# A change to a kernel

A Trainium2 kernel in raw Bass. Each change is traced through the code before it is run; then its result is given, and at the end why.

## The inputs

From the reference program:

~~~python
kernel_name = 'mk_sandwich_d1_jaxref_r4_0d2776'
~~~

The reference program's inputs, by name, type and shape:

~~~text
L0_attn_hidden_states: float32 [1, 2048, 1024]
L0_attn_Wq: float32 [1024, 1024]
L0_attn_Wk: float32 [1024, 1024]
L0_attn_Wv: float32 [1024, 1024]
L0_attn_Wo: float32 [1024, 1024]
L0_ffn_gate_codes: int32 [2752, 1024]
L0_ffn_gate_scales: float32 [2752, 16]
L0_ffn_up_codes: int32 [2752, 1024]
L0_ffn_up_scales: float32 [2752, 16]
L0_ffn_down_codes: int32 [1024, 2752]
L0_ffn_down_scales: float32 [1024, 43]
~~~

## The kernel

This version passes the check below. Parts that the changes do not touch are left out, as marked.

~~~python
from contextlib import ExitStack
import numpy as np
import concourse.bass as bass
from concourse import mybir
from concourse.alu_op_type import AluOpType as ALU
F32 = mybir.dt.float32
F16 = mybir.dt.float16
BF16 = mybir.dt.bfloat16
I32 = mybir.dt.int32
U32 = mybir.dt.uint32
ACT = mybir.ActivationFunctionType
AX_X = mybir.AxisListType.X
P = 128
S = 2048
E = 1024
HEADS = 16
D = E // HEADS
HALF = D // 2
I = 2752
BLOCK = 64
ST = S // P
KT = E // P
CH = 512
SC = S // CH
GW = 2 * P
NG = -(-I // GW)
IP = NG * GW
UNITS = KT * GW // CH
EPS = 1e-5
H_SCALE = 2.0 ** 10
W_SCALE = 2.0 ** 14
QKV_DOWN = 2.0 ** -20
P_SCALE = 2.0 ** 15
MASKED = -(2.0 ** 100)
# ... lines 35 to 38 left out
ZERO_CODE = 7
def nf4_line(i, j):
    a, b = np.float32(NF4[i]), np.float32(NF4[j])
    slope = np.float32(np.float64(b) - np.float64(a)) if j > i else np.float32(0.31)
    for k in sorted(range(-60, 61), key=abs):
        d = np.float32(slope + np.float32(k) * np.spacing(slope))
        e0 = np.float32(np.float64(a) - (i - ZERO_CODE) * np.float64(d))
        for m in sorted(range(-8, 9), key=abs):
            e = np.float32(e0 + np.float32(m) * np.spacing(e0))
            if all(np.float32(np.float64(c - ZERO_CODE) * np.float64(d) + np.float64(e)) == v
                   for c, v in ((i, a), (j, b))):
                return float(d), float(e)
    raise ValueError("no such line")
BELOW = [nf4_line(0, 0), nf4_line(1, 2), nf4_line(3, 4), nf4_line(5, 6)]
ABOVE = [nf4_line(8, 9), nf4_line(10, 11), nf4_line(12, 13), nf4_line(14, 15)]
class Signal:
    def __init__(self, sem, credit=0):
        self.sem, self.credit = sem, credit
    def done(self, item):
        return item + 1 + self.credit
    def room(self, item):
        return item + 1
class Loads:
    def __init__(self, sems, n=1):
        self.sems, self.n = sems, n
    def done(self, use):
        return (use + 1) * (16 * self.n)
class Step:
    def __init__(self, u, turn=None):
        self.u, self.turn = u, turn
    def has(self, k, n):
        return self.turn is not None or 0 <= self.u + k < n
    def item(self, k):
        return self.u + k if self.turn is None else self.turn * 2 + (self.u + k)
    def use(self, k):
        return (self.u + k) // 2 if self.turn is None else self.turn + (self.u + k) // 2
    def slot(self, k):
        return (self.u + k) % 2
def pipeline(eng, step, before, after, n):
    lo = after + after % 2
    hi = n - before - before % 2
    for s in range(-before, lo):
        step(Step(s))
    with eng.Fori(0, (hi - lo) // 2) as turn:
        for u in range(2):
            step(Step(lo + u, turn))
    for s in range(hi, n + after):
        step(Step(s))
class Count:
    def __init__(self, sem, base=0):
        self.sem, self.at = sem, base
    def one(self):
        self.at = self.at + 1
        return 1
def build(nc, x, wq, wk, wv, wo, cos, sin, codes, scales, scales_flat, out):
    ctx = ExitStack()
    with ctx:
        def sb(name, shape, dt, c=ctx):
            return c.enter_context(nc.sbuf_tensor(name, shape, dt))
        def ps(name, shape, dt, c):
            return c.enter_context(nc.psum_tensor(name, shape, dt))
        def sem(name):
            return ctx.enter_context(nc.semaphore(name))
        def signal(name, credit=0):
            return Signal(sem(name), credit)
        def loads(name, slots=1, n=1):
            return Loads([sem(f"{name}{i}") for i in range(slots)], n)
        qk_dram = nc.dram_tensor("qk_pairs", (2, HEADS, 2, D, S), F16, kind="Internal").ap()
        x1_dram = nc.dram_tensor("x1_rows", (S, E), F32, kind="Internal").ap()
        region1 = sb("region1", [P, 2 * KT * S], F16)
        region2 = sb("region2", [P, 2 * KT * S], F16)
        hT = region1[:, :].rearrange("p (a k s) -> p a k s", a=2, k=KT)
        o_rows = region1[:, :].bitcast(F32).rearrange("p (t e) -> p t e", t=ST)
        y_rows = region1[:, :].bitcast(F32).rearrange("p (t e) -> p t e", t=ST)
        wv_f32 = region2[:, 0:2 * KT * E].bitcast(F32).rearrange("p (k n) -> p k n", k=KT)
        v_rows = region2[:, :].rearrange("p (t h c) -> p t h c", t=ST, h=HEADS)
        xnT = region2[:, :].rearrange("p (a k s) -> p a k s", a=2, k=KT)
        absmax = sb("absmax", [P, 8], F32)
        allmax = sb("allmax", [P, 8], F32)
        p2 = sb("p2", [P, 8], F32)
        wfac = sb("wfac", [P, 8], F32)
        coef = sb("coef", [P, 8], F32)
        minus_half = sb("minus_half", [P, 1], F32)
        eps = sb("eps", [P, 1], F32)
        c04 = ctx.enter_context(ExitStack())
        ident = sb("ident", [P, P], F32, c04)
        ident_bf = sb("ident_bf", [P, P], BF16, c04)
        mask_f32 = sb("mask_f32", [P, P], F32, c04)
        mask_bf = sb("mask_bf", [P, P], BF16, c04)
        sums = sb("sums", [P, ST, HEADS, SC], F32, c04)
        Q_, K_, O_, V_, G_, U_, D_ = range(7)
        def col(t, n):
            return t[:, n:n + 1]
        def powers(v, chain, a, b):
            v.tensor_scalar(p2[:, a:b], allmax[:, a:b], 2.0 ** -60, 2.0 ** 60, ALU.max, ALU.min).then_inc(chain.sem, chain.one())
            v.wait_ge(chain.sem, chain.at)
            v.tensor_single_scalar(p2[:, a:b].bitcast(U32), p2[:, a:b].bitcast(U32), 0x7F800000,
                                              ALU.bitwise_and).then_inc(chain.sem, chain.one())
            v.wait_ge(chain.sem, chain.at)
            v.reciprocal(wfac[:, a:b], p2[:, a:b]).then_inc(chain.sem, chain.one())
            v.wait_ge(chain.sem, chain.at)
            v.tensor_scalar(wfac[:, a:b], wfac[:, a:b], W_SCALE, None, ALU.mult).then_inc(chain.sem, chain.one())
            v.wait_ge(chain.sem, chain.at)
        def product(v, chain, n, cols, factor):
            v.tensor_scalar(col(coef, n), col(p2, cols[0]), factor, None, ALU.mult).then_inc(chain.sem, chain.one())
            for c in cols[1:]:
                v.wait_ge(chain.sem, chain.at)
                v.tensor_scalar(col(coef, n), col(coef, n), col(p2, c), None, ALU.mult).then_inc(chain.sem, chain.one())
        c01 = ctx.enter_context(ExitStack())
        wv_pair = sb("wv_pair", [P, 2, KT, E], F16, c01)
        c0 = ctx.enter_context(ExitStack())
        flat = sb("flat", [P, 3, I * E // BLOCK // P], F32, c0)
        vmax = sb("vmax", [P, KT], F32, c0)
        d_wv = loads("d_wv", KT)
        d_flat = loads("d_flat", 1, 3)
        s_c0 = sem("s_c0")
        s_max0 = signal("s_max0")
        s_all0 = signal("s_all0")
        s_id = signal("s_id")
        s_fac0 = signal("s_fac0")
        s_wvhi = signal("s_wvhi")
        with nc.Block() as block:
            @block.sync
            def _(sp):
                wv_v = wv.rearrange("(k p) n -> p k n", p=P)
                for m in range(3):
                    sp.dma_start(flat[:, m, :], scales_flat[m]).then_inc(d_flat.sems[0], 16)
                for k in range(KT):
                    sp.dma_start(wv_f32[:, k, :], wv_v[:, k, :]).then_inc(d_wv.sems[k], 16)
            @block.gpsimd
            def _(pool):
                pool.memset(ident[:, :], 0.0).then_inc(s_id.sem, 1)
                pool.memset(mask_f32[:, :], 0.0).then_inc(s_id.sem, 1)
                pool.memset(minus_half[:, :], -0.5).then_inc(s_id.sem, 1)
                pool.memset(eps[:, :], EPS).then_inc(s_id.sem, 1)
                pool.wait_ge(s_id.sem, s_id.done(3))
                pool.affine_select(out=ident[:, :], in_=ident[:, :], compare_op=ALU.not_equal, fill=1.0,
                                   base=0, pattern=[[-1, P]], channel_multiplier=1).then_inc(s_id.sem, 1)
                pool.affine_select(out=mask_f32[:, :], in_=mask_f32[:, :], compare_op=ALU.is_ge, fill=MASKED,
                                   base=0, pattern=[[-1, P]], channel_multiplier=1).then_inc(s_id.sem, 1)
                pool.wait_ge(s_max0.sem, s_max0.done(0))
                pool.partition_all_reduce(allmax[:, V_:D_ + 1], absmax[:, V_:D_ + 1], P,
                                          bass.bass_isa.ReduceOp.max).then_inc(s_all0.sem, 1)
            @block.vector
            def _(v):
                chain = Count(s_c0)
                v.memset(sums[:, :, :, :], 0.0).then_inc(chain.sem, chain.one())
                v.wait_ge(s_id.sem, s_id.done(5))
                v.tensor_copy(ident_bf[:, :], ident[:, :]).then_inc(chain.sem, chain.one())
                v.tensor_copy(mask_bf[:, :], mask_f32[:, :]).then_inc(chain.sem, chain.one())
                v.wait_ge(d_flat.sems[0], d_flat.done(0))
                for m, c in enumerate((G_, U_, D_)):
                    v.tensor_reduce(col(absmax, c), flat[:, m, :], AX_X, ALU.max,
                                               apply_absolute_value=True).then_inc(chain.sem, chain.one())
                for k in range(KT):
                    v.wait_ge(d_wv.sems[k], d_wv.done(0))
                    v.tensor_reduce(col(vmax, k), wv_f32[:, k, :], AX_X, ALU.max,
                                               apply_absolute_value=True).then_inc(chain.sem, chain.one())
                v.wait_ge(chain.sem, chain.at)
                v.tensor_reduce(col(absmax, V_), vmax[:, :], AX_X, ALU.max).then_inc(s_max0.sem, 1)
                v.wait_ge(s_all0.sem, s_all0.done(0))
                powers(v, chain, V_, D_ + 1)
                product(v, chain, 2, [G_], 2.0 ** -24)
                product(v, chain, 4, [G_, U_, D_], 2.0 ** -7)
                v.wait_ge(chain.sem, chain.at)
                v.tensor_scalar(col(coef, 3), col(wfac, G_), 2.0 ** -45, None,
                                ALU.mult).then_inc(s_fac0.sem, 1)
                for k in range(KT):
                    v.wait_ge(s_wvhi.sem, s_wvhi.done(k))
                    v.scalar_tensor_tensor(out=wv_pair[:, 1, k, :], in0=wv_f32[:, k, :], scalar=col(wfac, V_),
                                           in1=wv_pair[:, 0, k, :], op0=ALU.mult, op1=ALU.subtract)
            @block.scalar
            def _(a):
                a.wait_ge(s_fac0.sem, s_fac0.done(0))
                for k in range(KT):
                    a.activation(wv_pair[:, 0, k, :], wv_f32[:, k, :], ACT.Copy,
                                 scale=col(wfac, V_)).then_inc(s_wvhi.sem, 1)
        c0.close()
        def layernorm_stats(v, chain, parts, st, variance):
            for n, part in enumerate(parts):
                v.bn_stats(st[:, 6 * n:6 * n + 6], part).then_inc(chain.sem, chain.one())
            v.wait_ge(chain.sem, chain.at)
            v.sem_inc(chain.sem, chain.one())
            v.bn_aggr(st[:, 12:14], st[:, 0:12]).then_inc(variance.sem, 1)
        def inverse_root(pool, st, own, root, i):
            pool.tensor_tensor(st[:, 13:14], st[:, 13:14], eps[:, :], ALU.add).then_inc(own.sem, 1)
            pool.wait_ge(own.sem, own.done(i))
            pool.tensor_tensor(st[:, 14:15], st[:, 13:14], minus_half[:, :], ALU.pow).then_inc(root.sem, 1)
        c1 = ctx.enter_context(ExitStack())
        xt = sb("xt", [P, 2, E], F32, c1)
        ht = sb("ht", [P, 2, E], F32, c1)
        wst = sb("wst", [P, 2, 3, CH], F32, c1)
        wmax = sb("wmax", [P, 3, ST], F32, c1)
        st1 = sb("st1", [P, 2, 16], F32, c1)
        tp = ps("tp1", [P, 2, KT, P], F32, c1)
        vp = ps("vp", [P, 2, 2, CH], F32, c1)
        d_x = loads("d_x", 2)
        d_ws = loads("d_ws", 2, 3)
        s_c1 = sem("s_c1")
        s_h = signal("s_h", 2)
        s_wm = signal("s_wm", 2)
        s_T1 = signal("s_T1", 2)
        s_thi = signal("s_thi")
        s_tlo = signal("s_tlo", 2)
        s_V = signal("s_V")
        s_vhi = signal("s_vhi")
        s_vlo = signal("s_vlo", 2)
        s_var1 = signal("s_var1")
        s_eps1 = signal("s_eps1")
        s_root1 = signal("s_root1")
        s_fac1 = signal("s_fac1")
        s_all1 = signal("s_all1")
        CHAIN1 = 4
        with nc.Block() as block:
            w_parts = [w.rearrange("r (b n) -> (r b) n", n=CH).rearrange("(i p) n -> i p n", p=P)
                       for w in (wq.rearrange("t p n -> (t p) n"), wk.rearrange("t p n -> (t p) n"), wo)]
            x_tiles = x.rearrange("(t p) e -> t p e", p=P)
            @block.sync
            def _(sp):
                def step(i, it, u):
                    sp.wait_ge(s_h.sem, s_h.room(i))
                    sp.dma_start(xt[:, u, :], x_tiles[bass.ds(i, 1)].rearrange("a p e -> p (a e)")
                                 ).then_inc(d_x.sems[u], 16)
                    sp.wait_ge(s_wm.sem, s_wm.room(i))
                    for m in range(3):
                        sp.dma_start(wst[:, u, m, :], w_parts[m][bass.ds(i, 1)].rearrange("a p e -> p (a e)")
                                     ).then_inc(d_ws.sems[u], 16)
                with sp.Fori(0, ST // 2) as it:
                    for u in range(2):
                        step(it * 2 + u, it, u)
            @block.tensor
            def _(pe):
                pe.sem_inc(s_T1.sem, s_T1.credit)
                def transposes(i, u):
                    pe.wait_ge(s_h.sem, s_h.done(i))
                    pe.wait_ge(s_tlo.sem, s_tlo.room(i))
                    for k in range(KT):
                        mm = pe.transpose(tp[:, u, k, :], ht[:, u, k * P:(k + 1) * P], ident[:, :])
                    mm.then_inc(s_T1.sem, 1)
                def project(i, u):
                    pe.wait_ge(s_tlo.sem, s_tlo.done(i))
                    pe.wait_ge(s_vlo.sem, s_vlo.room(i))
                    for n in range(2):
                        for k in range(KT):
                            for a, b in ((0, 0), (0, 1), (1, 0)):
                                mm = pe.matmul(vp[:, u, n, :], hT[:, a, k, bass.ds(i * P, P)],
                                               wv_pair[:, b, k, n * CH:(n + 1) * CH],
                                               start=(k == 0 and a == b), stop=(k == KT - 1 and a == 1))
                    mm.then_inc(s_V.sem, 1)
                transposes(0, 0)
                with pe.Fori(0, ST // 2 - 1) as it:
                    for u in range(2):
                        transposes(it * 2 + u + 1, 1 - u)
                        project(it * 2 + u, u)
                transposes(ST - 1, 1)
                project(ST - 2, 0)
                project(ST - 1, 1)
            @block.scalar
            def _(a):
                def hi(i, u):
                    a.wait_ge(s_T1.sem, s_T1.done(i))
                    a.activation(hT[:, 0, :, bass.ds(i * P, P)], tp[:, u, :, :], ACT.Copy).then_inc(s_thi.sem, 1)
                def v_hi(i, u):
                    a.wait_ge(s_V.sem, s_V.done(i))
                    a.activation(v_rows[:, bass.ds(i, 1), :, 0:D].rearrange("p a h d -> p (a h) d"),
                                 vp[:, u, :, :].rearrange("p n (h d) -> p (n h) d", d=D), ACT.Copy,
                                 scale=QKV_DOWN).then_inc(s_vhi.sem, 1)
                hi(0, 0)
                with a.Fori(0, ST // 2 - 1) as it:
                    for u in range(2):
                        hi(it * 2 + u + 1, 1 - u)
                        v_hi(it * 2 + u, u)
                hi(ST - 1, 1)
                v_hi(ST - 2, 0)
                v_hi(ST - 1, 1)
            @block.vector
            def _(v):
                for s in (s_h, s_wm, s_tlo, s_vlo):
                    v.sem_inc(s.sem, s.credit)
                def rows(i, it, u):
                    chain = Count(s_c1, i * CHAIN1)
                    v.wait_ge(d_x.sems[u], d_x.done(it))
                    layernorm_stats(v, chain, (xt[:, u, 0:CH], xt[:, u, CH:E]), st1[:, u, :], s_var1)
                    v.wait_ge(d_ws.sems[u], d_ws.done(it))
                    for m in range(3):
                        mx = v.tensor_reduce(wmax[:, m, bass.ds(i, 1)], wst[:, u, m, :], AX_X, ALU.max,
                                             apply_absolute_value=True)
                    mx.then_inc(s_wm.sem, 1)
                    v.wait_ge(s_root1.sem, s_root1.done(i))
                    v.tensor_scalar(st1[:, u, 14:15], st1[:, u, 14:15], H_SCALE, None, ALU.mult).then_inc(chain.sem, chain.one())
                    v.wait_ge(chain.sem, chain.at)
                    v.wait_ge(s_T1.sem, s_T1.room(i))
                    v.tensor_scalar(ht[:, u, :], xt[:, u, :], st1[:, u, 12:13], st1[:, u, 14:15],
                                    ALU.subtract, ALU.mult).then_inc(s_h.sem, 1)
                def lo(i, u):
                    v.wait_ge(s_thi.sem, s_thi.done(i))
                    v.tensor_tensor(hT[:, 1, :, bass.ds(i * P, P)], tp[:, u, :, :],
                                    hT[:, 0, :, bass.ds(i * P, P)], ALU.subtract).then_inc(s_tlo.sem, 1)
                def v_lo(i, u):
                    v.wait_ge(s_vhi.sem, s_vhi.done(i))
                    v.scalar_tensor_tensor(
                        out=v_rows[:, bass.ds(i, 1), :, D:2 * D].rearrange("p a h d -> p (a h) d"),
                        in0=vp[:, u, :, :].rearrange("p n (h d) -> p (n h) d", d=D), scalar=QKV_DOWN,
                        in1=v_rows[:, bass.ds(i, 1), :, 0:D].rearrange("p a h d -> p (a h) d"),
                        op0=ALU.mult, op1=ALU.subtract).then_inc(s_vlo.sem, 1)
                rows(0, 0, 0)
                rows(1, 0, 1)
                lo(0, 0)
                with v.Fori(0, ST // 2 - 1) as it:
                    for u in range(2):
                        rows(it * 2 + u + 2, it + 1, u)
                        lo(it * 2 + u + 1, 1 - u)
                        v_lo(it * 2 + u, u)
                lo(ST - 1, 1)
                v_lo(ST - 2, 0)
                v_lo(ST - 1, 1)
                chain = Count(s_c1, ST * CHAIN1)
                v.wait_ge(s_wm.sem, s_wm.done(ST - 1))
                v.tensor_reduce(absmax[:, 0:3], wmax[:, :, :], AX_X, ALU.max).then_inc(s_fac1.sem, 1)
                v.wait_ge(s_all1.sem, s_all1.done(0))
                powers(v, chain, Q_, O_ + 1)
                product(v, chain, 0, [Q_, K_], 2.0 ** -11)
                product(v, chain, 1, [V_, O_], 2.0 ** -18)
                v.wait_ge(chain.sem, chain.at)
            @block.gpsimd
            def _(pool):
                with pool.Fori(0, ST // 2) as it:
                    for u in range(2):
                        pool.wait_ge(s_var1.sem, s_var1.done(it * 2 + u))
                        inverse_root(pool, st1[:, u, :], s_eps1, s_root1, it * 2 + u)
                pool.wait_ge(s_fac1.sem, s_fac1.done(0))
                pool.partition_all_reduce(allmax[:, 0:3], absmax[:, 0:3], P,
                                          bass.bass_isa.ReduceOp.max).then_inc(s_all1.sem, 1)
        c1.close()
        c01.close()
        c2 = ctx.enter_context(ExitStack())
        cos_sb = sb("cos_sb", [P, S], F32, c2)
        sin_sb = sb("sin_sb", [P, S], F32, c2)
        wt = sb("wt", [P, 2, KT, P], F32, c2)
        wt_pair = sb("wt_pair", [P, 2, 2, KT, P], F16, c2)
        swap = sb("swap", [P, 2, CH], F32, c2)
        rot = sb("rot", [P, 2, 2, CH], F32, c2)
        r_pair = sb("r_pair", [P, 2, 2, S], F16, c2)
        pq = ps("pq", [P, SC, CH], F32, c2)
        d_tab = loads("d_tab", 1, 2)
        d_wt = loads("d_wt", 2)
        d_qk = loads("d_qk", 2, 8)
        s_wthi = signal("s_wthi")
        s_wtlo = signal("s_wtlo", 2)
        s_pq = signal("s_pq", 2 * SC)
        s_sw = signal("s_sw")
        s_t1 = signal("s_t1", SC)
        s_t2 = signal("s_t2", 2)
        s_r = signal("s_r")
        s_rhi = signal("s_rhi", 2)
        s_rlo = signal("s_rlo", 2)
        JT = 2 * KT
        with nc.Block() as block:
            @block.sync
            def _(sp):
                for u in range(2):
                    sp.sem_inc(d_qk.sems[u], 16 * 8)
                def load(t, u):
                    sp.wait_ge(s_wtlo.sem, s_wtlo.room(t * 2 + u))
                    w = (wq, wk)[u]
                    sp.dma_start(wt[:, u, :, :], w[bass.ds(t, 1)].rearrange("a p (k c) -> p (a k) c", c=P)
                                 ).then_inc(d_wt.sems[u], 16)
                def store(t, u):
                    sp.wait_ge(s_rlo.sem, s_rlo.done((t * 2 + u) * SC + SC - 1))
                    for part in range(2):
                        for odd in range(2):
                            for h in range(2):
                                r0 = (odd * 2 + h) * HALF
                                sp.dma_start(
                                    qk_dram[u, bass.ds(t * 2 + h, 1), part, odd * HALF:(odd + 1) * HALF, :]
                                    .rearrange("a r s -> (a r) s"),
                                    r_pair[r0:r0 + HALF, u, part, :]).then_inc(d_qk.sems[u], 16)
                load(0, 0)
                sp.dma_start(cos_sb[:, :], cos).then_inc(d_tab.sems[0], 16)
                sp.dma_start(sin_sb[:, :], sin).then_inc(d_tab.sems[0], 16)
                load(0, 1)
                with sp.Fori(0, KT - 1) as t:
                    for u in range(2):
                        load(t + 1, u)
                        store(t, u)
                for u in range(2):
                    store(KT - 1, u)
                for u in range(2):
                    sp.wait_ge(d_qk.sems[u], d_qk.done(KT))
            @block.tensor
            def _(pe):
                pe.sem_inc(s_pq.sem, s_pq.credit)
                with pe.Fori(0, KT) as t:
                    for u in range(2):
                        j = t * 2 + u
                        pe.wait_ge(s_wtlo.sem, s_wtlo.done(j))
                        for c in range(SC):
                            pe.wait_ge(s_t1.sem, s_t1.room(j * SC + c))
                            for k in range(KT):
                                for a, b in ((0, 0), (0, 1), (1, 0)):
                                    mm = pe.matmul(pq[:, c, :], wt_pair[:, u, a, k, :],
                                                   hT[:, b, k, c * CH:(c + 1) * CH],
                                                   start=(k == 0 and a == b), stop=(k == KT - 1 and a == 1))
                            mm.then_inc(s_pq.sem, 1)
            @block.scalar
            def _(a):
                a.sem_inc(s_rhi.sem, s_rhi.credit)
                def weights(t, u):
                    a.wait_ge(d_wt.sems[u], d_wt.done(t))
                    a.wait_ge(s_pq.sem, s_pq.room((t * 2 + u) * SC + SC - 1))
                    a.activation(wt_pair[:, u, 0, :, :], wt[:, u, :, :], ACT.Copy,
                                 scale=col(wfac, (Q_, K_)[u])).then_inc(s_wthi.sem, 1)
                def swaps(t, u, c):
                    n = (t * 2 + u) * SC + c
                    a.wait_ge(s_pq.sem, s_pq.done(n))
                    a.wait_ge(s_t2.sem, s_t2.room(n))
                    a.activation(swap[0:64, c % 2, :], pq[64:128, c, :], ACT.Copy)
                    a.activation(swap[64:128, c % 2, :], pq[0:64, c, :], ACT.Copy).then_inc(s_sw.sem, 1)
                def hi(t, u, c):
                    a.wait_ge(s_r.sem, s_r.done((t * 2 + u) * SC + c))
                    if c == 0:
                        a.wait_ge(d_qk.sems[u], d_qk.done(t))
                    a.activation(r_pair[:, u, 0, c * CH:(c + 1) * CH], rot[:, c % 2, 0, :], ACT.Copy,
                                 scale=QKV_DOWN).then_inc(s_rhi.sem, 1)
                def tile(t, u, last):
                    for c in range(SC):
                        swaps(t, u, c)
                        if c == 1 and not last:
                            weights(t + u, 1 - u)
                        hi(t, u, c)
                weights(0, 0)
                with a.Fori(0, KT - 1) as t:
                    tile(t, 0, False)
                    tile(t, 1, False)
                tile(KT - 1, 0, False)
                tile(KT - 1, 1, True)
            @block.vector
            def _(v):
# ... lines 477 to 479 left out
                def weights(t, u):
                    v.wait_ge(s_wthi.sem, s_wthi.done(t * 2 + u))
                    v.scalar_tensor_tensor(out=wt_pair[:, u, 1, :, :], in0=wt[:, u, :, :],
                                           scalar=col(wfac, (Q_, K_)[u]), in1=wt_pair[:, u, 0, :, :],
                                           op0=ALU.mult, op1=ALU.subtract).then_inc(s_wtlo.sem, 1)
# ... lines 485 to 508 left out
                tile(KT - 1, 0, False)
                tile(KT - 1, 1, True)
        c2.close()
        order = [15, 3, 11, 7, 14, 2, 10, 6, 13, 1, 9, 5, 12, 0, 8, 4]
# ... lines 513 to 515 left out
        NT, NCH = len(tiles), sum(chunks)
        S_RING, P_RING, T_RING, PT_RING = 5, 8, 2, 4
        assert NCH % S_RING == NCH % P_RING == NCH % T_RING == NCH % PT_RING == 0
        def width(m, c):
            return min(SC, tiles[m][1] + 1 - SC * c)
        place = [(m, c) for m in range(NT) for c in range(chunks[m])]
        LAG_EXP, LAG_T, LAG_PV = 4, 6, 8
        def slots(eng, slot):
            def look(t, z, last):
                def at(lag):
                    g0 = z - lag
                    if g0 < 0 or (last and g0 >= NCH):
                        return None
                    return (t, g0, t * NCH + g0) if g0 < NCH else (t + 1, g0 - NCH, t * NCH + g0)
                return at
# ... lines 531 to 535 left out
            for z in range(LAG_PV, LAG_PV + NCH):
                slot(look(HEADS // 2 - 1, z, True))
        c3 = ctx.enter_context(ExitStack())
        q_sb = sb("q_sb", [P, 2, S], F16, c3)
# ... lines 540 to 561 left out
        with nc.Block() as block:
# ... lines 563 to 577 left out
            def _(pool):
                with pool.Fori(0, HEADS // 2) as t:
                    for m in range(NT):
                        pool.wait_ge(s_cm.sem, s_cm.done(t * NT + m))
                        pool.tensor_tensor(nbias[:, m:m + 1], mx[:, m, 0:1], col(coef, 0),
                                           ALU.mult).then_inc(s_nb.sem, 1)
            @block.tensor
            def _(pe):
                for s in (s_QK, s_PT, s_PV):
                    pe.sem_inc(s.sem, s.credit)
                def logits(t, g0, g):
# ... lines 589 to 595 left out
                    for part in range(2):
                        mm = pe.matmul(bank, q_sb[:, u, qt * P:(qt + 1) * P],
                                       k_sb[:, u, part, c * CH:c * CH + w * P],
                                       start=(part == 0), stop=(part == 1 and not diagonal))
                    if diagonal:
                        mm = pe.matmul(sp_[:, g0 % S_RING, (w - 1) * P:w * P], ident_bf[:, :],
                                       mask_bf[:, :], start=False, stop=True)
                    mm.then_inc(s_QK.sem, 1)
                def transposes(t, g0, g):
                    w = width(*place[g0])
                    pe.wait_ge(s_P.sem, s_P.done(g))
                    pe.wait_ge(s_ptlo.sem, s_ptlo.room(g))
                    for k in range(w):
                        mm = pe.transpose(tp3[:, g0 % T_RING, k * P:(k + 1) * P],
                                          probs[:, g0 % P_RING, k * P:(k + 1) * P], ident[:, :])
                    mm.then_inc(s_PT.sem, 1)
                def times_v(t, g0, g):
                    m, c = place[g0]
# ... lines 614 to 617 left out
                    for k in range(width(m, c)):
# ... lines 619 to 622 left out
                        pe.matmul(op[:, :], pt_pair[:, g0 % PT_RING, 0, at], v_at,
                                  start=(kt == 0), stop=False)
                        mm = pe.matmul(op[:, 0:D], pt_pair[:, g0 % PT_RING, 1, at], v_hi_at,
                                       start=False, stop=(kt == qt))
                    mm.then_inc(s_PV.sem, 1)
                def slot(at):
                    for lag, stage in ((0, logits), (LAG_T, transposes), (LAG_PV, times_v)):
                        if at(lag):
                            stage(*at(lag))
# ... lines 632 to 635 left out
                def exponentials(t, g0, g):
                    m, c = place[g0]
                    (u, qt), w = tiles[m], width(m, c)
                    if c == 0:
                        a.wait_ge(s_nb.sem, s_nb.done(t * NT + m))
                    a.wait_ge(s_PT.sem, s_PT.room(g))
                    a.activation(probs[:, g0 % P_RING, 0:w * P], sp_[:, g0 % S_RING, 0:w * P],
                                 ACT.Exp, bias=nbias[:, m:m + 1], scale=col(coef, 0),
                                 accum_out=sums[:, qt, bass.ds(t * 2 + u, 1), c:c + 1]
                                 .rearrange("p a c -> p (a c)")).then_inc(s_P.sem, 1)
                def hi(t, g0, g):
                    w = width(*place[g0])
                    a.wait_ge(s_PT.sem, s_PT.done(g))
                    a.wait_ge(s_PV.sem, s_PV.room(g))
                    a.activation(pt_pair[:, g0 % PT_RING, 0, 0:w * P], tp3[:, g0 % T_RING, 0:w * P],
                                 ACT.Copy, scale=P_SCALE).then_inc(s_pthi.sem, 1)
                def p_v_lo(t, g0, g):
                    m, c = place[g0]
                    if c == chunks[m] - 1:
                        a.wait_ge(s_PV.sem, s_PV.done(g))
                        a.wait_ge(s_o.sem, s_o.room(t * NT + m))
                        a.activation(o_lo[:, m % 2, :], op[:, D:2 * D], ACT.Copy).then_inc(s_olo.sem, 1)
                def slot(at):
                    for lag, stage in ((LAG_EXP, exponentials), (LAG_T, hi), (LAG_PV, p_v_lo)):
                        if at(lag):
                            stage(*at(lag))
                slots(a, slot)
            @block.vector
            def _(v):
                for s in (s_ptlo, s_o):
                    v.sem_inc(s.sem, s.credit)
                def maximum(t, g0, g):
                    m, c = place[g0]
                    v.wait_ge(s_QK.sem, s_QK.done(g))
                    v.tensor_reduce(mx[:, m, c:c + 1], sp_[:, g0 % S_RING, 0:width(m, c) * P], AX_X, ALU.max,
                                    negate=True).then_inc(s_mx.sem, 1)
                def tile_maximum(t, g0, g):
                    m, c = place[g0]
                    if c == chunks[m] - 1:
                        v.wait_ge(s_mx.sem, s_mx.done(g))
                        if c:
                            v.tensor_reduce(mx[:, m, 0:1], mx[:, m, 0:c + 1], AX_X,
                                            ALU.min).then_inc(s_cm.sem, 1)
                        else:
                            v.sem_inc(s_cm.sem, 1)
                def lo(t, g0, g):
                    w = width(*place[g0])
                    v.wait_ge(s_pthi.sem, s_pthi.done(g))
                    v.scalar_tensor_tensor(out=pt_pair[:, g0 % PT_RING, 1, 0:w * P],
                                           in0=tp3[:, g0 % T_RING, 0:w * P], scalar=P_SCALE,
                                           in1=pt_pair[:, g0 % PT_RING, 0, 0:w * P], op0=ALU.mult,
                                           op1=ALU.subtract).then_inc(s_ptlo.sem, 1)
                def output(t, g0, g):
                    m, c = place[g0]
                    u, qt = tiles[m]
                    if c == chunks[m] - 1:
                        v.wait_ge(s_olo.sem, s_olo.done(t * NT + m))
                        o_at = o_rows[:, qt, bass.ds((t * 2 + u) * D, D)]
                        v.tensor_tensor(o_at, op[:, 0:D], o_lo[:, m % 2, :], ALU.add).then_inc(s_o.sem, 1)
                def slot(at):
                    for lag, stage in ((0, maximum), (LAG_PV, output), (0, tile_maximum), (LAG_T, lo)):
                        if at(lag):
                            stage(*at(lag))
# ... lines 699 to 738 left out
        def scaled_variance(v, st, n, variance):
            v.tensor_scalar(st[:, 13:14], st[:, 13:14], col(coef, n), col(coef, n), ALU.mult, ALU.mult
                            ).then_inc(variance.sem, 1)
        def norm_scale(v, chain, st, n):
            v.tensor_scalar(st[:, 14:15], st[:, 14:15], col(coef, n), None, ALU.mult).then_inc(chain.sem, chain.one())
            v.wait_ge(chain.sem, chain.at)
            return v.tensor_scalar(st[:, 15:16], st[:, 12:13], st[:, 14:15], -1.0, ALU.mult, ALU.mult)
        with nc.Block() as block:
# ... lines 747 to 755 left out
                def load(st):
                    i, u = st.item(1), st.slot(1)
                    sp.wait_ge(d_x1.sems[u], d_x1.done(st.use(1)))
                    sp.wait_ge(s_xn.sem, s_xn.room(i))
                    sp.dma_start(xres[:, u, :], x_tiles[bass.ds(i, 1)].rearrange("a p e -> p (a e)")
                                 ).then_inc(d_xr.sems[u], 16)
                def step(st):
                    if st.has(-1, ST):
                        i, u = st.item(-1), st.slot(-1)
                        sp.wait_ge(s_x1.sem, s_x1.done(i))
                        sp.dma_start(x1_dram[bass.ds(i * P, P), :], xres[:, u, :]).then_inc(d_x1.sems[u], 16)
                    if st.has(1, ST):
                        load(st)
# ... lines 769 to 772 left out
            def _(pool):
                with pool.Fori(0, ST // 2) as it:
                    for u in range(2):
                        pool.wait_ge(s_var4.sem, s_var4.done(it * 2 + u))
                        inverse_root(pool, st4[:, u, 0:16], s_eps4, s_root4, it * 2 + u)
                        pool.wait_ge(s_var5.sem, s_var5.done(it * 2 + u))
                        inverse_root(pool, st4[:, u, 16:36], s_eps5, s_root5, it * 2 + u)
            @block.tensor
            def _(pe):
# ... lines 782 to 784 left out
                def step(st):
                    if st.has(1, ST):
# ... lines 787 to 789 left out
                        for k in range(KT):
                            mm = pe.transpose(tp4[:, k, :], on[:, k * P:(k + 1) * P], ident[:, :])
                        mm.then_inc(s_t4.sem, 1)
                    if st.has(0, ST):
                        i, u = st.item(0), st.slot(0)
                        pe.wait_ge(s_ol4.sem, s_ol4.done(i))
                        pe.wait_ge(s_ap.sem, s_ap.room(i))
                        for n in range(2):
                            for k in range(KT):
                                for a, b in ((0, 0), (0, 1), (1, 0)):
                                    mm = pe.matmul(ap4[:, u, n, :], oT[:, u, a, k, :],
                                                   wo_pair[:, b, k, n * CH:(n + 1) * CH],
                                                   start=(k == 0 and a == b), stop=(k == KT - 1 and a == 1))
                        mm.then_inc(s_mm.sem, 1)
                    if st.has(-1, ST):
                        i, u = st.item(-1), st.slot(-1)
                        pe.wait_ge(s_xn.sem, s_xn.done(i))
                        pe.wait_ge(s_xlo.sem, s_xlo.room(i))
                        for k in range(KT):
                            mm = pe.transpose(tp5[:, k, :], xn[:, u, k * P:(k + 1) * P], ident[:, :])
                        mm.then_inc(s_t5.sem, 1)
                pipeline(pe, step, 2, 2, ST)
            @block.scalar
# ... lines 813 to 944 left out
        LEAD = 2 * UNITS
        PER = 3 * UNITS
        EVS = 2 * SC
        ADDS = 8 * SC
        LINE_ROOM = [-2, -2, -1, 0, 1, 1, 2, 3]
# ... lines 950 to 964 left out
        def unit_place(r, par):
            m, q = divmod(r, UNITS)
            cols = slice(q * CH, (q + 1) * CH)
            if m == 0:
                return 2, wd[:, 0, cols], wd[:, 1, cols], q
            return m - 1, wgu[:, 1 - par, m - 1, 0, cols], wgu[:, 1 - par, m - 1, 1, cols], q
        def groups(eng, body):
            with eng.Fori(0, (NG - 1) // 2) as it:
                for par in range(2):
                    body(it * 2 + par, par, False)
            body(NG - 1, (NG - 1) % 2, True)
        assert NG % 2 == 1 and LEAD % 2 == 0 and PER % 2 == 0
        with nc.Block() as block:
            @block.sync
            def _(sp):
                def load(n, slot, m, g, q):
                    sp.wait_ge(s_c7.sem, s_c7.room(n))
                    sp.wait_ge(s_w.sem, s_w.room(n))
                    cols = slice(q * CH, (q + 1) * CH)
                    sp.dma_start(cst[:, slot, :], codes[m][bass.ds(g, 1), :, cols].rearrange("a p c -> p (a c)")
                                 ).then_inc(d_st.sems[slot], 16)
                    for half in range(2):
                        sp.dma_start(sst[half * BLOCK:(half + 1) * BLOCK, slot, :],
                                     scales[m][bass.ds(g, 1), half, cols].to_broadcast([BLOCK, CH])
                                     ).then_inc(d_st.sems[slot], 16)
                for n in range(LEAD):
                    load(n, n % 2, n // UNITS, 0, n % UNITS)
                def body(g, par, last):
                    for r in range(UNITS if last else PER):
                        m, _, _, q = unit_place(r, par)
                        load(g * PER + (LEAD + r), r % 2, m, g if r < UNITS else g + 1, q)
# ... lines 996 to 999 left out
                def rows(st):
                    if st.has(1, ST):
                        i, u = st.item(1), st.slot(1)
                        sp.wait_ge(d_out.sems[u], d_out.done(st.use(1)))
                        sp.dma_start(x1t[:, u, :], x1_tiles[bass.ds(i, 1)].rearrange("a p e -> p (a e)")
                                     ).then_inc(d_x1l.sems[u], 16)
                    if st.has(0, ST):
                        i, u = st.item(0), st.slot(0)
                        sp.wait_ge(s_out.sem, s_out.done(i))
                        sp.dma_start(out_tiles[bass.ds(i, 1)].rearrange("a p e -> p (a e)"), x1t[:, u, :]
                                     ).then_inc(d_out.sems[u], 16)
# ... lines 1011 to 1014 left out
            def _(pool):
                pool.memset(y_rows[:, :, :], 0.0).then_inc(s_z.sem, 1)
                with pool.Fori(0, ST // 2) as it:
                    for u in range(2):
                        pool.wait_ge(s_var6.sem, s_var6.done(it * 2 + u))
                        inverse_root(pool, st6[:, u, :], s_eps6, s_root6, it * 2 + u)
            @block.tensor
            def _(pe):
                pe.sem_inc(s_u.sem, s_u.credit)
                pe.sem_inc(s_y.sem, s_y.credit)
                def body(g, par, last):
                    def gate_up(c):
                        tok = slice(c * CH, (c + 1) * CH)
                        for t in range(2):
                            e = c * 2 + t
                            pe.wait_ge(s_it.sem, s_it.room(g * EVS + e))
                            for m, s in ((0, s_g), (1, s_u)):
                                for k in range(KT):
                                    col0 = k * GW + t * P
                                    for a, b in ((0, 0), (0, 1), (1, 0)):
                                        mm = pe.matmul(gp[:, e % 2, m, :], wgu[:, par, m, a, col0:col0 + P],
                                                       xnT[:, b, k, tok], start=(k == 0 and a == b),
                                                       stop=(k == KT - 1 and a == 1))
                                mm.then_inc(s.sem, 1)
                    def down(c):
                        pe.wait_ge(s_ilo.sem, s_ilo.done(g * EVS + (c * 2 + 1)))
                        for j in range(SC):
                            for n in range(2):
                                d = c * 8 + j * 2 + n
                                pe.wait_ge(s_add.sem, s_add.room(g * ADDS + d))
                                for t in range(2):
                                    for a, b in ((0, 0), (0, 1), (1, 0)):
                                        mm = pe.matmul(yp[:, d % 4, :], inter[:, c % 2, a, t, j * P:(j + 1) * P],
                                                       wd[:, b, t * E + n * CH:t * E + (n + 1) * CH],
                                                       start=(t == 0 and a == b), stop=(t == 1 and a == 1))
                                mm.then_inc(s_y.sem, 1)
                    pe.wait_ge(s_wlo.sem, s_wlo.done(g * PER + (LEAD - 1)))
                    gate_up(0)
# ... lines 1053 to 1064 left out
                def one_line(n, k):
                    slope = (BELOW + ABOVE)[k][0]
                    a.wait_ge(s_use.sem, n * 6 + (6 + LINE_ROOM[k]))
                    a.activation(line[:, k % 4, :], code7[:, :], ACT.Identity, scale=slope,
                                 bias=offsets[:, k:k + 1]).then_inc(s_L.sem, 1)
                def lines_below(n, slot, use):
                    a.wait_ge(d_st.sems[slot], d_st.done(use))
                    a.wait_ge(s_L.sem, s_L.done(n * 8 + (-1)))
                    a.activation(code7[:, :], cst[:, slot, :], ACT.Identity, bias=offsets[:, 8:9]
                                 ).then_inc(s_c7.sem, 1)
                    a.wait_ge(s_c7.sem, s_c7.done(n))
                    for k in range(4):
                        one_line(n, k)
                def lines_above(n):
                    for k in range(4, 8):
                        one_line(n, k)
                def first_high(n):
                    m, q = divmod(n, UNITS)
                    a.wait_ge(s_w.sem, s_w.done(n))
                    a.activation(wgu[:, 0, m, 0, q * CH:(q + 1) * CH], below[:, n % 2, :], ACT.Copy,
                                 scale=col(wfac, G_ + m)).then_inc(s_whi.sem, 1)
# ... lines 1086 to 1092 left out
                    def weight_high(r):
                        m, hi_out, _, _ = unit_place(r, par)
                        a.wait_ge(s_w.sem, s_w.done(g * PER + (LEAD + r)))
                        if r < UNITS:
                            a.wait_ge(s_y.sem, s_y.done(g * ADDS + (-1)))
                        else:
                            a.wait_ge(s_u.sem, s_u.done(g * EVS + (-1)))
                        a.activation(hi_out, below[:, r % 2, :], ACT.Copy, scale=col(wfac, G_ + m)
                                     ).then_inc(s_whi.sem, 1)
                    def inter_high(e):
                        a.wait_ge(s_it.sem, s_it.done(g * EVS + e))
                        a.wait_ge(s_y.sem, s_y.room(g * ADDS + (e // 2 * 8 + 7)))
                        a.activation(inter[:, e // 2 % 2, 0, e % 2, :], sg[:, e % 2, :], ACT.Copy
                                     ).then_inc(s_ihi.sem, 1)
                    def high(of):
                        if of and of[0] == "DQ":
                            weight_high(of[1])
                        elif of:
                            inter_high(of[1])
# ... lines 1112 to 1133 left out
                def norm_rows(i):
                    u = i % 2
                    a.wait_ge(s_rs6.sem, s_rs6.done(i))
                    a.wait_ge(s_out.sem, s_out.room(i))
                    a.activation(yn[:, u, :], y_rows[:, i, :], ACT.Identity, bias=st6[:, u, 15:16],
                                 scale=st6[:, u, 14:15]).then_inc(s_yn.sem, 1)
# ... lines 1140 to 1148 left out
                def first(n, out, k, op):
                    v.wait_ge(s_L.sem, s_L.done(n * 8 + (k + 1)))
                    v.scalar_tensor_tensor(out=out, in0=line[:, k % 4, :], scalar=0.0,
                                           in1=line[:, (k + 1) % 4, :], op0=op, op1=op).then_inc(s_use.sem, 1)
                def more(n, out, k, op):
                    v.wait_ge(s_L.sem, s_L.done(n * 8 + k))
                    v.wait_ge(s_use.sem, n * 6 + (6 + {2: 1, 3: 2, 6: 4, 7: 5}[k]))
                    v.tensor_tensor(out, out, line[:, k % 4, :], op).then_inc(s_use.sem, 1)
# ... lines 1157 to 1172 left out
                def weight_low(n, slot, m, lo_out, hi_out):
                    v.wait_ge(s_whi.sem, s_whi.done(n))
                    v.scalar_tensor_tensor(out=lo_out, in0=below[:, slot, :], scalar=col(wfac, G_ + m),
                                           in1=hi_out, op0=ALU.mult, op1=ALU.subtract).then_inc(s_wlo.sem, 1)
                def first_low(n):
                    m, q = divmod(n, UNITS)
                    cols = slice(q * CH, (q + 1) * CH)
                    weight_low(n, n % 2, m, wgu[:, 0, m, 1, cols], wgu[:, 0, m, 0, cols])
# ... lines 1181 to 1187 left out
                    def add(c, k):
                        d = c * 8 + k
                        j, n = divmod(k, 2)
                        y_at = y_rows[:, c * SC + j, n * CH:(n + 1) * CH]
                        v.wait_ge(s_y.sem, s_y.done(g * ADDS + d))
                        v.wait_ge(s_add.sem, s_add.room(g * ADDS + d))
                        v.tensor_tensor(y_at, yp[:, d % 4, :], y_at, ALU.add).then_inc(s_add.sem, 1)
                    def low(of):
                        if of and of[0] == "DQ":
                            r = of[1]
                            m, hi_out, lo_out, _ = unit_place(r, par)
                            weight_low(g * PER + (LEAD + r), r % 2, m, lo_out, hi_out)
                        elif of:
                            e = of[1]
                            v.wait_ge(s_ihi.sem, s_ihi.done(g * EVS + e))
                            v.tensor_tensor(inter[:, e // 2 % 2, 1, e % 2, :], sg[:, e % 2, :],
                                            inter[:, e // 2 % 2, 0, e % 2, :], ALU.subtract
                                            ).then_inc(s_ilo.sem, 1)
# ... lines 1206 to 1241 left out
                def statistics(i):
                    u = i % 2
                    chain = Count(s_c6, i * CHAIN6)
                    v.wait_ge(s_yn.sem, s_yn.room(i))
                    v.wait_ge(s_add.sem, s_add.done((NG - 1) * ADDS + (i * 2 + 1)))
                    layernorm_stats(v, chain, (y_rows[:, i, 0:CH], y_rows[:, i, CH:E]), st6[:, u, :], s_raw6)
                    v.wait_ge(s_raw6.sem, s_raw6.done(i))
                    scaled_variance(v, st6[:, u, :], 4, s_var6)
                def factors(i):
                    chain = Count(s_c6, i * CHAIN6 + CHAIN6 - 1)
                    v.wait_ge(s_root6.sem, s_root6.done(i))
                    norm_scale(v, chain, st6[:, i % 2, :], 4).then_inc(s_rs6.sem, 1)
                v.wait_ge(s_z.sem, s_z.done(0))
                def output(i):
                    v.wait_ge(d_x1l.sems[i % 2], d_x1l.done(i // 2))
                    v.wait_ge(s_yn.sem, s_yn.done(i))
                    v.tensor_tensor(x1t[:, i % 2, :], x1t[:, i % 2, :], yn[:, i % 2, :], ALU.add
                                    ).then_inc(s_out.sem, 1)
                groups(v, body)
        c5.close()
def kernel(**inputs):
# ... lines 1263 to 1267 left out
    def tiled(w):
        w = np.ascontiguousarray(w)[:, order].reshape(KT, P, KT, P)
        return np.ascontiguousarray(w.transpose(2, 1, 0, 3)).reshape(KT, P, E)
# ... lines 1271 to 1273 left out
    cos = np.ascontiguousarray(np.tile(np.cos(angle.astype(np.float64)).astype(np.float32).T, (4, 1)))
    sin = np.ascontiguousarray(np.tile(np.sin(angle.astype(np.float64)).astype(np.float32).T, (4, 1)))
    def padded(a, axis, n):
        widths = [(0, 0), (0, 0)]
        widths[axis] = (0, n - a.shape[axis])
        return np.pad(np.ascontiguousarray(a), widths)
# ... lines 1280 to 1295 left out
    t = {k: nc.dram_tensor(f"in_{k}", a.shape, mybir.dt.from_np(a.dtype), kind="ExternalInput").ap()
         for k, a in arrays.items()}
    out = nc.dram_tensor("out_0", (S, E), F32, kind="ExternalOutput").ap()
# ... lines 1299 to 1305 left out
~~~

## The check

Each version is built for the chip and then run in the instruction-level simulator with its race detector on. The run must end, and the outputs must be finite and agree with the reference within bounds. A version can fail by a data race, a semaphore race, a deadlock, NaN or inf, wrong values, a read of memory that it has not written, or a refusal by the build. The simulator fills memory that was never written with NaN and refuses most reads of bytes that still belong to an earlier tile. The race detector takes semaphore waits and drains, with what follows from them, as order. Queue order serves between TensorE's matmuls and transposes, except in the row-tile case below; on another engine it does not order a compute instruction's write after an earlier compute instruction's read, whatever the distance. It also counts as data races, when nothing orders them, two engines on one PSUM bank and 32-partition quadrant, reads included; two matmuls from different row tiles of one tiling mode into one bank and quadrant; and two Pool instructions in which different Q7 cores both read or both write the same 16 partitions, the cores being counted from each operand's start partition. A wait on an engine's compute instruction covers its earlier compute instructions. Most reads of SBUF or PSUM bytes last written under another tensor's name are refused, padding included.

## Change 1, to the kernel above

~~~diff
--- before.py
+++ after.py
@@ -273,7 +273,7 @@
                     pe.wait_ge(s_h.sem, s_h.done(i))
                     pe.wait_ge(s_tlo.sem, s_tlo.room(i))
                     for k in range(KT):
-                        mm = pe.transpose(tp[:, u, k, :], ht[:, u, k * P:(k + 1) * P], ident[:, :])
+                        mm = pe.matmul(tp[:, u, k, :], ht[:, u, k * P:(k + 1) * P], ident[:, :], start=True, stop=True)
                     mm.then_inc(s_T1.sem, 1)
                 def project(i, u):
                     pe.wait_ge(s_tlo.sem, s_tlo.done(i))
~~~

### Trace

1. The diff has one hunk, in `transposes(i, u)` of the second block's tensor queue. `pe.transpose(tp[:, u, k, :], ht[...], ident[:, :])` becomes `pe.matmul(..., start=True, stop=True)` with the same three operands in the same places. It touches PSUM tensor `tp`, SBUF `ht` and `ident`, and `s_T1` through `mm.then_inc`. No shape, index, wait or increment is altered.

2. What does the new instruction compute? A matmul is `lhsT.T @ rhs`. Here lhsT is `ht[:, u, k*P:(k+1)*P]`, shape [128, 128], and rhs is `ident`, [128, 128]. Element [m, n] is the sum over p of ht[p, k*128+m] * ident[p, n], which is ht[n, k*128+m]. For k=0 that is columns 0 to 127 of the row tile, turned; for k=3, 384 to 511; for k=7, 896 to 1023. The output has 128 partitions and 128 columns, matching `tp[:, u, k, :]`. The Trainium skill's tensor engine page gives a transpose as `in.T @ identity`, so the operand order carries over without a swap.

3. Are the operands legal? `ht` and `ident` are both F32 in SBUF, starting at partition 0, so the tile position is (0, 0). The output is F32 in PSUM, as a matmul output has to be on this chip. It is 128 columns, 512 bytes. With `tp` of 2*8*128*4 = 8192 bytes, each u takes 4096 bytes or two banks, with k=0..3 in the first and k=4..7 in the second; no output crosses a bank. An fp32 matmul loads its own weights, so no separate load is needed. Closed on legality.

4. Do the accumulation flags damage neighbours? With `start=True`, block k=1 clears the written bits of the whole bank that already holds block k=0. The PSUM page states that only bits are cleared and data stays. Block k=0 was complete after its one matmul, because `stop=True` ends it and nothing adds to it later. Trip k=1 therefore overwrites columns 128 to 255 and leaves 0 to 127 as they are. The same holds for k=5 against k=4. If the fp32 product is made in several passes, they belong to one block and finish before the next k on this in-order queue. Could a group in `vp` share the bank? `vp` is 2*2*512*4 = 8192 bytes, four full banks, and `tp` is four full banks; the two fill the eight exactly. Every open `project` group lies in its own bank of `vp`, so no clear reaches it.

5. Are the values kept? A transpose moves bits; a matmul multiplies and adds. For each output one product is ht * 1.0 and 127 are ht * 0.0. `ident` is made by `pool.memset(ident, 0.0)` and an `affine_select` that fills 1.0 on the diagonal, so its entries are exactly 0 and 1. Zero times a finite value adds nothing; zero times an infinity would give NaN. Is `ht` finite? It is `(x - mean) * root * H_SCALE`, where the root is taken of variance plus `eps`; at about 1024 times a few, it is finite.

6. Can a reduced-precision product lose bits? The operands are F32, not a narrower type, so no bf16 rounding is written in the code. The consumer `hi` makes an fp16 part and `lo` subtracts it from `tp`, so about 22 bits are used. The Trainium skill does not say how an fp32 product is split; pieces multiplied by 1.0 and added in FP32 give the value back. This remains a small residue of doubt, not a finding.

7. Are order and counts whole? Trip i=0: `pe.wait_ge(s_h.sem, s_h.done(0))` waits for 0+1+2 = 3, the credit plus one write of `ht`. `s_tlo.room(0)` is 1, met by the credit of 2. The eighth `mm` increments `s_T1` from 2 to 3, and `hi(0, 0)` waits for 3. Middle trip i=8, u=0: `s_tlo.room(8)` = 9 = 2 + 7, so `lo` of tiles 0 to 6 is over, and tile 6 was the last in slot 0. Last trip i=15, u=1: room 16 needs tiles through 13, the last in slot 1; `s_T1` ends at 18 = `done(15)`.

8. Does the increment cover all eight blocks? It sits on k=7, and matmuls start and complete in program order, so k=0..6 are done. `rows` reuses `ht` slot u only after `s_T1.room(i)`, which counts that same increment. The wait pairs are unchanged.

9. Weighing: no race, count or bank fault appears. The riskiest access is the whole-bank bit clear by each `start=True`; it closes because every block is one finished group with `stop=True` and `vp` has banks of its own. Precision of an fp32 identity product is the only remaining risk. The forecast is that the check is passed, with this stage slower.

Verdict before the run: it passes the check (chance of passing: 93 in 100).

### Result

The version passed the check. It also gave the right result on a Trainium2 chip.

## Why change 1 passed

A near version read memory that it had not written, or went out of bounds:

~~~text
RuntimeError: Attempt to read data for psum tensor tp1 (id: 1) accessed memory that's partially uninitialized
~~~

From that version to this one:

~~~diff
--- before.py
+++ after.py
@@ -274,5 +274,5 @@
                     pe.wait_ge(s_tlo.sem, s_tlo.room(i))
                     for k in range(KT):
-                        mm = pe.matmul(tp[:, u, k, 0:65], ht[:, u, k * P:(k + 1) * P], ident[:, 0:65], start=True, stop=True)
+                        mm = pe.matmul(tp[:, u, k, :], ht[:, u, k * P:(k + 1) * P], ident[:, :], start=True, stop=True)
                     mm.then_inc(s_T1.sem, 1)
                 def project(i, u):
~~~

Besides the values, every word of `tp` must be written before ScalarE reads it: `hi` copies the whole slot with `tp[:, u, :, :]`, eight blocks of 128 columns, and `lo` then reads the same slot. The new line writes `tp[:, u, k, :]` with `ident[:, :]` as the moving operand, so each k fills 128 partitions by 128 columns and the eight k fill the slot.

The near version had `0:65` on both the output and `ident`, leaving columns 65 to 127, 63 of 128, unwritten in each block. The message names `tp1` as partially uninitialized; the read it stopped is likely the first `hi(0, 0)`, since the message names no instruction.

The values hold because a matmul computes `lhsT.T @ rhs` (tensor engine page), and a right-hand identity of 0.0 and 1.0 gives the transpose of `ht`. Each `start=True` clears written-bits over the whole bank, not data (PSUM page). No later matmul accumulates onto a finished block, so nothing is lost. `tp` and `vp` take 8192 bytes per partition each, four banks each, so an open `project` group is not touched. The chip run agrees with the simulator.

The trace in hindsight. Steps 2, 4 and 5 decide it: shape and orientation, the bank-wide bit clear, and the exact identity. Step 3 gives the full 128-column output that the near version lacked, though no step set the written extent against what `hi` reads. Steps 4 and 9 credit `stop=True` with closing a block; the PSUM page gives `last_mm` no observable effect. On the chip the protection is that no later matmul adds to those columns. The recount of step 7 holds: 3, 9 = 2 + 7, 16 and 18. Step 6's doubt about the fp32 product is settled within the check's bounds by the pass and the chip's right result. Step 4's several passes are a guess about the build. Step 9's "with this stage slower" is not run.

To carry over. When a PE transpose becomes a matmul against an identity, check the orientation `lhsT.T @ rhs`, that the moving operand's columns cover every PSUM column the consumer reads, and that no open accumulation group shares a bank with the new `start=True`.
